# A change to a kernel

A Trainium2 kernel in Tile for eight cores. Each change is traced through the code before it is run; then its result is given, and at the end why.

## The inputs

From the reference program:

~~~python
kernel_name = 'mk_conv_preact_d1_conv_nchw128_1e71f8'
~~~

The reference program's inputs, by name, type and shape, before any split over the cores:

~~~text
x: bfloat16 [1, 128, 224, 224]
L0_conv_b_rel_table: bfloat16 [169, 4]
L0_conv_b_qkv_w: bfloat16 [384, 128]
L0_conv_b_proj_w: bfloat16 [128, 128]
L0_conv_b_proj_b: bfloat16 [128]
L0_conv_b_ln_g: bfloat16 [128]
L0_conv_b_ln_b: bfloat16 [128]
L0_conv_b_fc1_w: bfloat16 [512, 128]
L0_conv_b_fc1_b: bfloat16 [512]
L0_conv_b_fc2_w: bfloat16 [128, 512]
L0_conv_b_fc2_b: bfloat16 [128]
L0_conv_g_rel_table: bfloat16 [3969, 4]
L0_conv_g_qkv_w: bfloat16 [384, 128]
L0_conv_g_proj_w: bfloat16 [128, 128]
L0_conv_g_proj_b: bfloat16 [128]
L0_conv_g_ln_g: bfloat16 [128]
L0_conv_g_ln_b: bfloat16 [128]
L0_conv_g_fc1_w: bfloat16 [512, 128]
L0_conv_g_fc1_b: bfloat16 [512]
L0_conv_g_fc2_w: bfloat16 [128, 512]
L0_conv_g_fc2_b: bfloat16 [128]
~~~

## The kernel

This version passes the check below. Parts that the changes do not touch are left out, as marked.

~~~python
import numpy as np
import concourse.bass as bass
from concourse import mybir
BF = mybir.dt.bfloat16
F32 = mybir.dt.float32
AF = mybir.ActivationFunctionType
OP = mybir.AluOpType
ET = mybir.EngineType
ALL = [list(range(8))]
SQ = float(np.sqrt(32.0))
NF = 6272
SH = 25.0
LIM = 60.0
def input_shard_spec():
    return {}
def kernel(tc, ins, outs):
    nc = tc.nc
    act, vec, pool, pe, sp = nc.scalar, nc.vector, nc.gpsimd, nc.tensor, nc.sync
    pid = nc.partition_id()
    act.preload_act_table_set("natural_log_exp_and_others")
    W = {k[8:]: v for k, v in ins.items() if k != "x"}
    xf = ins["x"][:, :, :, :].rearrange("o c h w -> (o c) (h w)")
    xu = xf.rearrange("p (c u) -> p c u", u=392)
    of = outs[0][:, :, :, :].rearrange("o c h w -> (o c) (h w)")
# ... lines 25 to 33 left out
    blk[113:] = 0.0
    dlt = np.zeros((128, 49))
    for p in range(49):
        dlt[p, p] = dlt[64 + p, p] = -1.0
    aug = np.zeros((128, 1))
    aug[32] = aug[64] = 1.0
    cdat = np.concatenate([eye, eye - 1.0 / 128, np.tile(np.eye(32)[::-1], (4, 1)), np.ones((128, 32)),
                           np.full((128, 1), 1.0 / 128), np.zeros((128, 31)), flip, blk, dlt, -eye, aug, np.kron(np.eye(4), np.eye(32)[::-1]), np.kron(np.eye(2), np.ones((64, 64)))], 1)
# ... lines 42 to 48 stand in the diff
    R1 = nc.dram_tensor("R1", [8, 128, 128 * 28], BF)
    open_pools = []
    def enter(cm):
        open_pools.append(cm)
        return cm.__enter__()
    cst = enter(tc.tile_pool(name="cst", bufs=1))
    S_pool = enter(tc.tile_pool(name="S", bufs=2, space=bass.MemoryType.PSUM))
    A_pool = enter(tc.tile_pool(name="A", bufs=2, space=bass.MemoryType.PSUM))
    M_pool = enter(tc.tile_pool(name="M", bufs=2, space=bass.MemoryType.PSUM))
    def mt():
        return M_pool.tile([128, 512], F32, name="mt")
    def at():
        return A_pool.tile([128, 512], F32, name="at")
    def st():
        return S_pool.tile([128, 2, 512], F32, name="st")
    cb = cst.tile([128, 1042], BF, name="cb")
    gr = cst.tile([128, 128], F32, name="gr")
    ident, cmat, i4, ones = cb[:, 0:128], cb[:, 128:256], cb[:, 256:288], cb[:, 288:320]
    inv = cb[:, 320:321]
    flp = cb[:, 352:480]
# ... lines 69 to 106 stand in the diff
        act.dma_start(out=pw[:], in_=W[pf + "_proj_w"][:, :])
        f1 = wp.tile([128, 4, 128], BF, name="f1" + pf)
        act.dma_start(out=f1[:], in_=W[pf + "_fc1_w"][:, :].rearrange("(j e) i -> e j i", j=4))
        f2 = wp.tile([128, 512], BF, name="f2" + pf)
        act.dma_start(out=f2[:], in_=W[pf + "_fc2_w"][:, :])
        v = wp.tile([128, 4], BF, name="v" + pf)
        for i, n in enumerate(["_proj_b", "_ln_g", "_ln_b", "_fc2_b"]):
# ... lines 114 to 119 stand in the diff
        pe.matmul(ps[:, 384:512], pw[:], cmat, start=True, stop=True)
        w4 = cst.tile([128, 4, 128], BF, name="w4" + pf)
        vec.tensor_copy(w4[:], ps[:].rearrange("p (j f) -> p j f", j=4))
        r["q"], r["k"], r["v"], r["p"] = (w4[:, j, :] for j in range(4))
        ps = mt()
        for j in range(4):
            pe.matmul(ps[:, j * 128:(j + 1) * 128], f2[:, j * 128:(j + 1) * 128], ident, start=True, stop=True)
        w2t = wp.tile([128, 4, 128], BF, name="w2t" + pf)
        vec.tensor_copy(w2t[:], ps[:].rearrange("p (j f) -> p j f", j=4))
        ps = mt()
# ... lines 130 to 142 left out
        vec.tensor_scalar(out=tf[:, 1, :], in0=tf[:, 0, :], scalar1=gf[:, 1:2], scalar2=None, op0=OP.mult)
# ... lines 144 to 148 left out
        on = wp.tile([128, 128], BF, name="on" + pf)
# ... lines 150 to 153 left out
            vec.tensor_scalar(out=bc[:, i, :], in0=on[:], scalar1=s, scalar2=None, op0=OP.mult)
        pc = ps[:, 256:384]
        pe.matmul(pc, bc[:, 0, :], nhl[:, 0, :], start=True, stop=False)
        pe.matmul(pc, bc[:, 0, :], nhl[:, 1, :], start=False, stop=False)
        for j in range(4):
            pe.matmul(pc, bc[:, 2 + j, :], w2t[:, j, :], start=False, stop=False)
        pe.matmul(pc, bc[:, 1, :], ident, start=False, stop=True)
        cr = cst.tile([128, 128], F32, name="cr" + pf)
# ... lines 162 to 379 stand in the diff
            return cm.__enter__()
        p2 = enter2(tc.tile_pool(name="p2", bufs=1))
        kvp = enter2(tc.tile_pool(name="kvp", bufs=4))
        kv1 = enter2(tc.tile_pool(name="kv1", bufs=2))
# ... lines 384 to 391 stand in the diff
            Wq2 = p2.tile([128, 35, 32], BF, name="Wq2")
            Wf = rp.tile([128, 63 * 32], BF, name="Wf", bufs=1)
            for h in range(4):
                sp.dma_start(out=Wf[32 * h:32 * h + 32, :].rearrange("p (u j) -> p u j", j=32), in_=bass.AP(Ts[:].tensor, h * 3969, [[1, 32], [63, 63], [1, 32]]))
            vec.tensor_copy(Wk[:].rearrange("p u j -> p (u j)"), Wf[:, bass.ds(half * 512, 1504)])
            vec.tensor_copy(Wk2[:].rearrange("p u j -> p (u j)"), Wf[:, bass.ds(pid * 128, 1120)])
            Wg = rp.tile([128, 63 * 32], BF, name="Wg", bufs=1)
# ... lines 399 to 406 stand in the diff
                        yflat[:, bass.ds(arow * 112 + half * 3584, 3584)].rearrange("p (r b j) -> p r j b", r=16, b=7))
        Y0 = p2.tile([128, 7, 1024], BF, name="Y0")
        for r in range(2):
            vec.tensor_copy(Y0[:].rearrange("p b (r j) -> p r b j", r=32)[:, 16 * r:16 * r + 16],
                            yflat[:, bass.ds(arow * 112 + 3584 * r, 3584)].rearrange("p (r b j) -> p r b j", r=16, b=7))
        xr1 = zo1 = p2.tile([128, 128, 28], BF, name="zo1")
        sp.dma_start(out=xr1[:], in_=xu[:, :, bass.ds(pid * 28, 28)])
# ... lines 414 to 435 left out
        def g_v(src, vt):
            for t in range(2):
# ... lines 438 to 441 left out
                dst, sr = vt[:, t * 4:t * 4 + 4, :], ps[:].rearrange("p (j f) -> p j f", j=4)
# ... lines 443 to 451 left out
        def g_sq(kt):
            sq = rp.tile([128, 2, 1024], BF, name="ksq", bufs=1)
# ... lines 454 to 456 left out
        def g_rep(kt, sq, rep):
# ... lines 458 to 476 left out
            src = r1
            for n, dst in ((256, sq[:, :, 512:768]), (128, rep)):
# ... lines 479 to 486 left out
                src = dst
        def g_shift(kt, rep, qa, n, qt, proj, wq):
# ... lines 489 to 491 left out
            for qb in range(0, nb, 1 if exact else 2):
                if exact:
                    mx = rp.tile([128, 4, 2], F32, name="mx2")
                    for h in range(4):
                        hp, hh = h // 2, h % 2
# ... lines 497 to 548 left out
        def rowkv(a):
            yt = ytp.tile([128, 20, 8, 49], BF, name="Yt")
# ... lines 551 to 573 left out
            with tc.collective(replica_groups=ALL, shared_outs=[KV[a][:, :, :]], sems=1) as cc:
                (s0,) = cc.sems
                cc.remote_dma_broadcast_einops(KV[a][:, :, :], kv[:], remote_sem=s0, repeat="R p f -> S R p f")
                cc.wait_inc(s0, 16, acquire=[KV[a][:, :, :]])
# ... lines 578 to 605 left out
            yc = rp.tile([128, 512], BF, name="yc")
            act.activation(yc[:, :n], ps[:, :n], AF.Identity, bias=wg["cb"][:])
            sq = rp.tile([128, 512], BF, name="sq")
# ... lines 609 to 614 left out
            rs = rp.tile([128, 8], F32, name="rs")
# ... lines 616 to 624 left out
        def tail1():
            for c in range(7):
                def emit(j, pz, rs, c=c):
                    u = c * 4 + j
                    vec.scalar_tensor_tensor(out=zo1[:, :, u], in0=pz, scalar=rs, in1=xr1[:, :, u], op0=OP.mult, op1=OP.add)
                yield from g_tail(O2[:, c * 512:(c + 1) * 512], Yq1[:, c * 512:(c + 1) * 512], 512, emit)
            with tc.collective(replica_groups=ALL, shared_outs=[R1[:, :, :]], sems=1) as cc:
                (s0,) = cc.sems
                cc.remote_dma_broadcast_einops(R1[:, :, :], zo1[:].rearrange("p c u -> p (c u)"), remote_sem=s0, repeat="R p f -> S R p f")
                cc.wait_inc(s0, 16, acquire=[R1[:, :, :]])
# ... lines 635 to 650 left out
        def tail2(a):
# ... lines 652 to 654 left out
                def emit(j, pz, rs, c0=c0):
                    u = c0 // 128 + j
                    vec.scalar_tensor_tensor(out=zo[:, :, u], in0=pz, scalar=rs, in1=d["xr"][:, :, u], op0=OP.mult, op1=OP.add)
# ... lines 658 to 660 left out
            with tc.collective(replica_groups=ALL, shared_outs=[land], sems=1) as cc:
                (s0,) = cc.sems
                cc.remote_dma_broadcast_einops(land, zf, remote_sem=s0, repeat="R p f -> S p R f" if a == 2 else "R p f -> S R p f")
                cc.wait_inc(s0, 16, acquire=[land])
# ... lines 665 to 675 left out
        def emit_S(g, hp):
# ... lines 677 to 693 left out
            P = pp.tile([128, 2, 512], BF, name="P2")
# ... lines 695 to 699 left out
        def emit_AV(g):
            ph, b, k = groups[g]
            Ps = [state.pop((g, 0)), state.pop((g, 1))]
            if ph == 0:
                if k == 0:
                    state["av"] = (at(), at())
                av, sm = state["av"]
# ... lines 707 to 711 left out
                if k == 7:
                    lr = rp.tile([128, 512], F32, name="lr", bufs=1)
# ... lines 714 to 716 left out
                    rr = rp.tile([128, 512], BF, name="rr")
# ... lines 718 to 720 left out
            else:
# ... lines 722 to 726 left out
                av = state["av"]
                vt = wins2[b][1]
                for j in range(4):
                    kb = 4 * k + 3 - j
                    for isum in range(2):
                        for h in range(4):
                            pe.matmul(av[32 * h:32 * h + 32, isum * 128:isum * 128 + 128], ones if isum else vt[:, kb, 32 * h:32 * h + 32],
                                      Ps[h // 2][:, h % 2, j * 128:(j + 1) * 128], start=(k == 0 and j == 0 and isum == 0), stop=(k == 1 and j == 3 and isum == 1),
                                      tile_position=(0, 32 * h))
                if k == 1:
                    lr = rp.tile([128, 512], F32, name="lr", bufs=1)
# ... lines 738 to 740 left out
                    rr = rp.tile([128, 512], BF, name="rr")
# ... lines 742 to 744 left out
        jobs = []
# ... lines 746 to 757 left out
        def slot(g, left):
            act_j = sorted((j for j in jobs if j[0] <= g), key=lambda j: j[1])
            cum = 0
            rate = 0
            for j in act_j:
                cum += j[2]
                n = max((j[1] - g - 1) * 3 + left, 1)
                rate = max(rate, -(-cum // n))
            for _ in range(rate):
                live = [j for j in act_j if j[2] > 0]
                if not live:
                    break
                j = next((x for x in live if lock and x is lock[0]), live[0])
                cur[0] = j
                j[2] -= 1
                try:
                    next(j[3])
                except StopIteration:
                    j[2] = 0
                if j[2] == 0:
                    for _ in j[3]:
                        pass
                    jobs.remove(j)
        NG = len(groups)
        with tc.manual_schedule(engines={ET.PE, ET.Activation, ET.DVE}):
# ... lines 783 to 802 left out
            if not exact:
                vec.tensor_reduce(out=fm[:, 0:1], in_=flg[:], op=OP.max, axis=mybir.AxisListType.X)
                with tc.collective(replica_groups=ALL, shared_outs=[fa[:]], sems=1) as cc:
                    (s0,) = cc.sems
                    cc.remote_dma_broadcast_einops(fa[:], fm[:], remote_sem=s0, repeat="R p f -> S p R f")
                    cc.wait_inc(s0, 16, acquire=[fa[:]])
            for _ in tail2(2):
                pass
            for _ in out2(1):
                pass
        for cm in reversed(pools2):
            cm.__exit__(None, None, None)
    fm = cst.tile([128, 4], F32, name="fm")
    vec.memset(fm[:], 0.0)
    fa = cst.tile([128, 8, 4], F32, name="fa")
# ... lines 818 to 832 stand in the diff
~~~

## The check

Each version is built for the chip and then run in the instruction-level simulator with its race detector on. The run must end, and the outputs must be finite and agree with the reference within bounds. A version can fail by a data race, a semaphore race, a deadlock, NaN or inf, wrong values, a read of memory that it has not written, or a refusal by the build. The simulator fills memory that was never written with NaN and refuses most reads of bytes that still belong to an earlier tile. Tile gives a tile its slot at its first write; tiles of one tag take their slots in the order in which the code first writes them, while other ready work may be reordered; a deadlock over slots is found when the kernel is built.

## Change 1, to the kernel above

~~~diff
--- before.py
+++ after.py
@@ -42,7 +42,6 @@
     c_bf = nc.inline_tensor(cdat.astype(ml_dtypes.bfloat16), name="c_bf")
     c_gr = nc.inline_tensor(grp, name="c_gr")
     Ts = nc.dram_tensor("Ts", [4 * 63 * 63], BF)
-    YT = nc.dram_tensor("YT", [128, 7840], BF)
     G2 = [nc.dram_tensor(f"G2_{a}", [8, 128, 980], BF) for a in range(3)]
     KV = [nc.dram_tensor(f"KV_{a}", [8, 128, 3328], BF) for a in range(3)]
     R2 = [nc.dram_tensor(f"R2_{a}", [8, 128, 896], BF) for a in range(2)]
@@ -69,38 +68,13 @@
     flp4, blk64 = cb[:, 786:914], cb[:, 914:1042]
     blk2, dl49, nident = cb[:, 480:608], cb[:, 608:657], cb[:, 657:785]
     ytp = enter(tc.tile_pool(name="ytp", bufs=1))
-    y1c = tc.tile_pool(name="y1p", bufs=1)
-    y1p = y1c.__enter__()
-    Y1 = y1p.tile([128, 128, 49], BF, name="Y1")
-    s1 = tc.tile_pool(name="s1", bufs=1)
-    s1c = s1
-    s1 = s1.__enter__()
-    s1r = tc.tile_pool(name="s1r", bufs=3)
-    s1rc = s1r
-    s1r = s1r.__enter__()
-    xo = s1.tile([128, NF], BF, name="xo")
-    for p in range(4):
-        sp.dma_start(out=xo[:, p * 1568:(p + 1) * 1568], in_=xf[:, bass.ds(pid * NF + p * 1568, 1568)])
+    wplc = tc.tile_pool(name="wpl", bufs=1)
+    wpl = wplc.__enter__()
     act.dma_start(out=cb[:], in_=c_bf[:, :])
     act.dma_start(out=gr[:], in_=c_gr[:, :])
-    nch = 16
-    stt = s1.tile([128, nch, vec.BN_STATS_DIM], F32, name="stt")
-    for i in range(nch):
-        vec.bn_stats(stt[:, i, :], xo[:, i * 392:(i + 1) * 392])
-    mv = s1.tile([128, 2], F32, name="mv")
-    vec.bn_aggr(mv[:], stt[:])
-    mine = s1.tile([128, 2], F32, name="mine")
-    vec.tensor_copy(mine[:, 0:1], mv[:, 0:1])
-    vec.scalar_tensor_tensor(out=mine[:, 1:2], in0=mv[:, 0:1], scalar=mv[:, 0:1], in1=mv[:, 1:2], op0=OP.mult, op1=OP.add)
-    every = s1.tile([128, 8, 2], F32, name="every")
-    with tc.collective(replica_groups=ALL, shared_outs=[every[:]], sems=1) as cc:
-        (rs,) = cc.sems
-        cc.remote_dma_broadcast_einops(every[:], mine[:], remote_sem=rs, repeat="R p f -> S p R f")
-        cc.wait_inc(rs, 16, acquire=[every[:]])
     eps5 = cst.tile([128, 1], F32, name="eps5")
     vec.memset(eps5[:], 1e-5)
-    def prep(pf, wp):
-        r = {}
+    def load_w(pf, wp):
         wn = wp.tile([128, 3, 128], BF, name="wn" + pf)
         act.dma_start(out=wn[:], in_=W[pf + "_qkv_w"][:, :].rearrange("(j o) i -> o j i", j=3))
         pw = wp.tile([128, 128], BF, name="pw" + pf)
@@ -114,6 +88,9 @@
             act.dma_start(out=v[:, i:i + 1], in_=W[pf + n][:].rearrange("(p o) -> p o", o=1))
         b1 = wp.tile([128, 4], BF, name="b1" + pf)
         act.dma_start(out=b1[:], in_=W[pf + "_fc1_b"][:].rearrange("(j p) -> p j", j=4))
+        return wn, pw, f1, f2, v, b1
+    def prep(pf, wp, wn, pw, f1, f2, v, b1):
+        r = {}
         ps = mt()
         for j in range(3):
             pe.matmul(ps[:, j * 128:(j + 1) * 128], wn[:, j, :], ident, start=True, stop=True)
@@ -162,218 +139,371 @@
         vec.tensor_copy(cr[:], pc)
         r["c"] = cr
         return r
-    wb = prep("b", s1)
+    gs = cst.tile([128, 6], F32, name="gs")
     tb = W["b_rel_table"][:, :].tensor
-    braw = s1.tile([128, 49, 4], BF, name="braw")
-    vec.memset(braw[:], 0.0)
-    for w in range(2):
-        for i1 in range(7):
-            src = bass.AP(tb, i1 * 52, [[52, 7], [4, 7], [1, 28]])
-            pool.dma_start(out=braw[64 * w:64 * w + 49, 7 * i1:7 * i1 + 7, :].rearrange("p a h -> p (a h)"), in_=src)
-    B1 = s1.tile([128, 4, 8, 49], BF, name="B1")
-    B1t = s1.tile([128, 4, 8, 49], BF, name="B1t")
-    for i in range(8):
-        pool.tensor_copy(B1[:, :, i, :], braw[:].rearrange("p q h -> p h q"))
-        pool.tensor_copy(B1t[:, :, i, :], braw[:, ::-1, :].rearrange("p q h -> p h q"))
-    ps = mt()
-    pe.matmul(ps[:, 0:16], gr[:], every[:].rearrange("p r f -> p (r f)"), start=True, stop=True)
-    gs = s1.tile([128, 6], F32, name="gs")
-    vec.tensor_reduce(out=gs[:, 0:2], in_=ps[:, 0:16].rearrange("p (r f) -> p f r", f=2), op=OP.add, axis=mybir.AxisListType.X)
-    vec.tensor_mul(gs[:, 2:3], gs[:, 0:1], gs[:, 0:1])
-    vec.tensor_sub(gs[:, 2:3], gs[:, 1:2], gs[:, 2:3])
-    act.activation(gs[:, 3:4], gs[:, 2:3], AF.Ln, bias=eps5[:])
-    act.activation(gs[:, 4:5], gs[:, 3:4], AF.Exp, scale=-0.5)
-    vec.scalar_tensor_tensor(out=gs[:, 5:6], in0=gs[:, 0:1], scalar=-1.0, in1=gs[:, 4:5], op0=OP.mult, op1=OP.mult)
-    xn = s1.tile([128, NF + 512], BF, name="xn")
-    pool.memset(xn[:, NF:], 0.0)
-    for p in range(4):
-        src = xo[:, p * 1568:(p + 1) * 1568].rearrange("c (i q j) -> c i j q", i=7, q=32)
-        dst = xn[:, p * 1568:(p + 1) * 1568].rearrange("c (i j q) -> c i j q", i=7, j=7)
-        if p == 1 or p == 3:
-            act.activation(dst, src, AF.Identity, bias=gs[:, 5:6], scale=gs[:, 4:5])
-        else:
-            vec.tensor_scalar(out=dst, in0=src, scalar1=gs[:, 4:5], scalar2=gs[:, 5:6], op0=OP.mult, op1=OP.add)
-    qT = s1.tile([128, NF + 512], BF, name="qT")
-    pool.memset(qT[:, NF:], 0.0)
-    kT = s1.tile([128, NF + 512], BF, name="kT")
-    pool.memset(kT[:, NF:], 0.0)
-    V1 = s1.tile([128, 64, 128], BF, name="V1")
-    chunks = [(i * 512, min(512, NF - i * 512)) for i in range(13)]
-    for c0, n in chunks:
-        ps = mt()
-        pe.matmul(ps[:, :n], wb["q"], xn[:, c0:c0 + n], start=True, stop=True)
-        vec.tensor_scalar(out=qT[:, c0:c0 + n], in0=ps[:, :n], scalar1=SQ, scalar2=None, op0=OP.mult)
-        ps = mt()
-        pe.matmul(ps[:, :n], wb["k"], xn[:, c0:c0 + n], start=True, stop=True)
-        act.copy(kT[:, c0:c0 + n], ps[:, :n])
-    for g in range(16):
-        ps = mt()
-        for j in range(4):
-            for w in range(2):
-                pr = g * 4 + j
-                p, q = pr // 16, 2 * (pr % 16) + w
-                b0 = p * 1568 + q
-                pe.matmul(ps[64 * w:64 * w + 64, j * 128:(j + 1) * 128], xn[:, b0:b0 + 32 * 63 + 1:32], wb["v"], start=True, stop=True,
-                          tile_position=(0, 64 * w))
-        dst = V1[:, g * 4:g * 4 + 4, :]
-        src = ps[:].rearrange("p (j f) -> p j f", j=4)
-        if g % 2:
-            act.copy(dst, src)
-        else:
-            vec.tensor_copy(dst, src)
-    wg = prep("g", s1)
-    wa = {}
-    for nm in "qk":
-        t = cst.tile([128, 2, 128], BF, name="wa" + nm)
-        pool.memset(t[:], 0.0)
-        v = wg[nm].rearrange("p (a b) -> p a b", a=2)
-        vec.tensor_scalar(out=t[:, :, 0:32], in0=v[:, :, 0:32], scalar1=SQ if nm == "q" else 1.0, scalar2=None, op0=OP.mult)
-        vec.tensor_scalar(out=t[:, :, 96:128], in0=v[:, :, 32:64], scalar1=SQ if nm == "q" else 1.0, scalar2=None, op0=OP.mult)
-        wa[nm] = t
-    one32 = cst.tile([128, 1], F32, name="one32")
-    vec.tensor_copy(one32[:], cb[:, 785:786])
-    tiny = cst.tile([128, 1], F32, name="tiny")
-    vec.memset(tiny[:], 1e-37)
     half = pid % 2
     arow = pid // 2
-    tn = s1.tile([63, 63, 4], BF, name="tn")
-    act.dma_start(out=tn[:], in_=W["g_rel_table"][:, :].rearrange("(u v) h -> u v h", u=63))
-    tt = s1.tile([63, 4, 63], BF, name="tt")
-    pool.tensor_copy(tt[:], tn[:].rearrange("u v h -> u h v"))
-    act.dma_start(out=Ts[:].rearrange("(h u v) -> u h v", h=4, u=63), in_=tt[:])
-    bm = s1.tile([63, 2], F32, name="bm")
-    vec.tensor_reduce(out=bm[:, 0:1], in_=tt[:].rearrange("u h v -> u (h v)"), op=OP.max, axis=mybir.AxisListType.X)
-    vec.tensor_reduce(out=bm[:, 1:2], in_=tt[:].rearrange("u h v -> u (h v)"), op=OP.min, axis=mybir.AxisListType.X)
-    bmb = s1.tile([63, 2, 128], BF, name="bmb")
-    pb = mt()
+    wb, wg, wa, raww = {}, {}, {}, {}
+    one32 = cst.tile([128, 1], F32, name="one32")
+    tiny = cst.tile([128, 1], F32, name="tiny")
+    flg = cst.tile([128, 48], F32, name="flg")
+    nbm = cst.tile([128, 1], F32, name="nbm")
     bex = cst.tile([128, 2], F32, name="bex")
-    for i, op in ((0, OP.max), (1, OP.min)):
-        vec.tensor_scalar(out=bmb[:, i, :], in0=ones[0:63, 0:1].to_broadcast([63, 128]), scalar1=bm[:, i:i + 1], scalar2=None, op0=OP.mult)
-        pe.matmul(pb[:, 64 * i:64 * i + 63], bmb[:, i, :], ident[0:63, 0:63], start=True, stop=True)
-        vec.tensor_reduce(out=bex[:, i:i + 1], in_=pb[:, 64 * i:64 * i + 63], op=op, axis=mybir.AxisListType.X)
-    flg = cst.tile([128, 32], F32, name="flg")
-    vec.memset(flg[:], 0.0)
-    vec.tensor_sub(flg[:, 31:32], bex[:, 0:1], bex[:, 1:2])
-    nbm = cst.tile([128, 1], F32, name="nbm")
-    vec.tensor_scalar(out=nbm[:], in0=bex[:, 0:1], scalar1=-1.0, scalar2=None, op0=OP.mult)
     EB = [cst.tile([128, 4, 44, 32], BF, name="E1"), cst.tile([128, 4, 32, 32], BF, name="E2")]
-    for h in range(4):
-        raw = s1r.tile([128, 60, 32], BF, name="ebraw", bufs=1)
-        for r2 in range(4):
-            sp.dma_start(out=raw[32 * r2:32 * r2 + 32, :, :], in_=bass.AP(Ts[:].tensor, h * 3969 + (3 - r2) * 63, [[1, 32], [63, 60], [1, 32]]))
-        e = s1r.tile([128, 1920], BF, name="ebf", bufs=1)
-        for c0 in range(0, 1920, 480):
+    tn = wpl.tile([63, 63, 4], BF, name="tn")
+    def load_weights():
+        for pf in "bg":
+            raww[pf] = load_w(pf, wpl)
+        act.dma_start(out=tn[:], in_=W["g_rel_table"][:, :].rearrange("(u v) h -> u v h", u=63))
+    def setup_weights():
+        wb.update(prep("b", wpl, *raww["b"]))
+        wg.update(prep("g", wpl, *raww["g"]))
+        for nm in "qk":
+            t = cst.tile([128, 2, 128], BF, name="wa" + nm)
+            pool.memset(t[:], 0.0)
+            v = wg[nm].rearrange("p (a b) -> p a b", a=2)
+            vec.tensor_scalar(out=t[:, :, 0:32], in0=v[:, :, 0:32], scalar1=SQ if nm == "q" else 1.0, scalar2=None, op0=OP.mult)
+            vec.tensor_scalar(out=t[:, :, 96:128], in0=v[:, :, 32:64], scalar1=SQ if nm == "q" else 1.0, scalar2=None, op0=OP.mult)
+            wa[nm] = t
+        vec.tensor_copy(one32[:], cb[:, 785:786])
+        vec.memset(tiny[:], 1e-37)
+        tt = wpl.tile([63, 4, 63], BF, name="tt")
+        pool.tensor_copy(tt[:], tn[:].rearrange("u v h -> u h v"))
+        act.dma_start(out=Ts[:].rearrange("(h u v) -> u h v", h=4, u=63), in_=tt[:])
+        bm = wpl.tile([63, 2], F32, name="bm")
+        vec.tensor_reduce(out=bm[:, 0:1], in_=tt[:].rearrange("u h v -> u (h v)"), op=OP.max, axis=mybir.AxisListType.X)
+        vec.tensor_reduce(out=bm[:, 1:2], in_=tt[:].rearrange("u h v -> u (h v)"), op=OP.min, axis=mybir.AxisListType.X)
+        bmb = wpl.tile([63, 2, 128], BF, name="bmb")
+        pb = mt()
+        for i, op in ((0, OP.max), (1, OP.min)):
+            vec.tensor_scalar(out=bmb[:, i, :], in0=ones[0:63, 0:1].to_broadcast([63, 128]), scalar1=bm[:, i:i + 1], scalar2=None, op0=OP.mult)
+            pe.matmul(pb[:, 64 * i:64 * i + 63], bmb[:, i, :], ident[0:63, 0:63], start=True, stop=True)
+            vec.tensor_reduce(out=bex[:, i:i + 1], in_=pb[:, 64 * i:64 * i + 63], op=op, axis=mybir.AxisListType.X)
+        vec.memset(flg[:], 0.0)
+        vec.tensor_sub(flg[:, 31:32], bex[:, 0:1], bex[:, 1:2])
+        vec.tensor_scalar(out=nbm[:], in0=bex[:, 0:1], scalar1=-1.0, scalar2=None, op0=OP.mult)
+    def stage1(exact):
+        y1c = tc.tile_pool(name="y1p", bufs=1)
+        y1p = y1c.__enter__()
+        Y1 = y1p.tile([128, 128, 49], BF, name="Y1")
+        s1c = tc.tile_pool(name="s1", bufs=1)
+        s1 = s1c.__enter__()
+        s1rc = tc.tile_pool(name="s1r", bufs=3)
+        s1r = s1rc.__enter__()
+        xo = s1.tile([128, NF], BF, name="xo")
+        for p in range(4):
+            sp.dma_start(out=xo[:, p * 1568:(p + 1) * 1568], in_=xf[:, bass.ds(pid * NF + p * 1568, 1568)])
+        if not exact:
+            load_weights()
+            stt = s1.tile([128, 16, vec.BN_STATS_DIM], F32, name="stt")
+            for i in range(16):
+                vec.bn_stats(stt[:, i, :], xo[:, i * 392:(i + 1) * 392])
+            mv = s1.tile([128, 2], F32, name="mv")
+            vec.bn_aggr(mv[:], stt[:])
+            mine = s1.tile([128, 2], F32, name="mine")
+            vec.tensor_copy(mine[:, 0:1], mv[:, 0:1])
+            vec.scalar_tensor_tensor(out=mine[:, 1:2], in0=mv[:, 0:1], scalar=mv[:, 0:1], in1=mv[:, 1:2], op0=OP.mult, op1=OP.add)
+            every = s1.tile([128, 8, 2], F32, name="every")
+            with tc.collective(replica_groups=ALL, shared_outs=[every[:]], sems=1) as cc:
+                (rs,) = cc.sems
+                cc.remote_dma_broadcast_einops(every[:], mine[:], remote_sem=rs, repeat="R p f -> S p R f")
+                cc.wait_inc(rs, 16, acquire=[every[:]])
+            setup_weights()
             ps = mt()
-            pe.matmul(ps[:, :480], flp4, raw[:].rearrange("p u j -> p (u j)")[:, c0:c0 + 480], start=True, stop=True)
-            act.activation(e[:, c0:c0 + 480], ps[:, :480], AF.Exp, bias=nbm[:])
-        vec.tensor_copy(EB[0][:, h, :, :].rearrange("p u j -> p (u j)"), e[:, bass.ds(half * 512, 1408)])
-        vec.tensor_copy(EB[1][:, h, :, :].rearrange("p u j -> p (u j)"), e[:, bass.ds(pid * 128, 1024)])
-    O1 = s1.tile([128, NF], BF, name="O1")
-    for p in range(4):
-        for hr in range(2):
-            av = [at(), at()]
-            sm = [mt(), mt()]
-            dm = []
-            for hp in range(2):
+            pe.matmul(ps[:, 0:16], gr[:], every[:].rearrange("p r f -> p (r f)"), start=True, stop=True)
+            vec.tensor_reduce(out=gs[:, 0:2], in_=ps[:, 0:16].rearrange("p (r f) -> p f r", f=2), op=OP.add, axis=mybir.AxisListType.X)
+            vec.tensor_mul(gs[:, 2:3], gs[:, 0:1], gs[:, 0:1])
+            vec.tensor_sub(gs[:, 2:3], gs[:, 1:2], gs[:, 2:3])
+            act.activation(gs[:, 3:4], gs[:, 2:3], AF.Ln, bias=eps5[:])
+            act.activation(gs[:, 4:5], gs[:, 3:4], AF.Exp, scale=-0.5)
+            vec.scalar_tensor_tensor(out=gs[:, 5:6], in0=gs[:, 0:1], scalar=-1.0, in1=gs[:, 4:5], op0=OP.mult, op1=OP.mult)
+        xn = s1.tile([128, NF + 512], BF, name="xn")
+        pool.memset(xn[:, NF:], 0.0)
+        for p in range(4):
+            src = xo[:, p * 1568:(p + 1) * 1568].rearrange("c (i q j) -> c i j q", i=7, q=32)
+            dst = xn[:, p * 1568:(p + 1) * 1568].rearrange("c (i j q) -> c i j q", i=7, j=7)
+            if p == 1 or p == 3:
+                act.activation(dst, src, AF.Identity, bias=gs[:, 5:6], scale=gs[:, 4:5])
+            else:
+                vec.tensor_scalar(out=dst, in0=src, scalar1=gs[:, 4:5], scalar2=gs[:, 5:6], op0=OP.mult, op1=OP.add)
+        qT = s1.tile([128, NF + 512], BF, name="qT")
+        pool.memset(qT[:, NF:], 0.0)
+        kT = s1.tile([128, NF + 512], BF, name="kT")
+        pool.memset(kT[:, NF:], 0.0)
+        V1 = s1.tile([128, 64, 128], BF, name="V1")
+        O1 = s1.tile([128, NF], BF, name="O1")
+        chunks = [(i * 512, min(512, NF - i * 512)) for i in range(13)]
+        def qk(c):
+            c0, n = chunks[c]
+            ps = mt()
+            pe.matmul(ps[:, :n], wb["q"], xn[:, c0:c0 + n], start=True, stop=True)
+            vec.tensor_scalar(out=qT[:, c0:c0 + n], in0=ps[:, :n], scalar1=SQ, scalar2=None, op0=OP.mult)
+            ps = mt()
+            pe.matmul(ps[:, :n], wb["k"], xn[:, c0:c0 + n], start=True, stop=True)
+            act.copy(kT[:, c0:c0 + n], ps[:, :n])
+            yield
+        def vg(g):
+            ps = mt()
+            for j in range(4):
+                for w in range(2):
+                    pr = g * 4 + j
+                    b0 = pr // 16 * 1568 + 2 * (pr % 16) + w
+                    pe.matmul(ps[64 * w:64 * w + 64, j * 128:(j + 1) * 128], xn[:, b0:b0 + 32 * 63 + 1:32], wb["v"], start=True, stop=True,
+                              tile_position=(0, 64 * w))
+            dst = V1[:, g * 4:g * 4 + 4, :]
+            src = ps[:].rearrange("p (j f) -> p j f", j=4)
+            if g % 2:
+                act.copy(dst, src)
+            else:
+                vec.tensor_copy(dst, src)
+            yield
+        def tail(c):
+            c0, n = chunks[c]
+            nj = n // 128
+            ps = mt()
+            pe.matmul(ps[:, :n], wb["p"], O1[:, c0:c0 + n], start=True, stop=False)
+            pe.matmul(ps[:, :n], cmat, xn[:, c0:c0 + n], start=False, stop=True)
+            yc = s1r.tile([128, 512], BF, name="yc")
+            act.activation(yc[:, :n], ps[:, :n], AF.Identity, bias=wb["cb"][:])
+            sq = s1r.tile([128, 512], BF, name="sq")
+            (vec if c > 8 else pool).tensor_mul(sq[:, :n], yc[:, :n], yc[:, :n])
+            yield
+            pv = mt()
+            for j in range(nj):
+                pe.matmul(pv[:, j:j + 1], sq[:, j * 128:(j + 1) * 128], inv, start=True, stop=True)
+            rs = s1r.tile([128, 8], F32, name="rs")
+            act.activation(rs[:, 0:nj], pv[:, 0:nj], AF.Ln, bias=eps5[:])
+            act.activation(rs[:, 4:4 + nj], rs[:, 0:nj], AF.Exp, scale=-0.5)
+            yield
+            pz = mt()
+            for j in range(nj):
+                for t in range(2):
+                    pe.matmul(pz[:, j * 128:(j + 1) * 128], yc[:, j * 128:(j + 1) * 128], wb["m"][:, t, :], start=(t == 0), stop=(t == 1))
+            for j in range(nj):
+                vec.scalar_tensor_tensor(out=Y1[:, :, c0 // 128 + j], in0=pz[:, j * 128:(j + 1) * 128], scalar=rs[:, 4 + j:5 + j], in1=wb["c"][:], op0=OP.mult, op1=OP.add)
+            yield
+        braw = s1.tile([128, 49, 4], BF, name="braw")
+        vec.memset(braw[:], 0.0)
+        for w in range(2):
+            for i1 in range(7):
+                src = bass.AP(tb, i1 * 52, [[52, 7], [4, 7], [1, 28]])
+                pool.dma_start(out=braw[64 * w:64 * w + 49, 7 * i1:7 * i1 + 7, :].rearrange("p a h -> p (a h)"), in_=src)
+        if exact:
+            B1 = s1.tile([128, 4, 8, 49], BF, name="B1")
+            B1t = s1.tile([128, 4, 8, 49], BF, name="B1t")
+            for i in range(8):
+                pool.tensor_copy(B1[:, :, i, :], braw[:].rearrange("p q h -> p h q"))
+                pool.tensor_copy(B1t[:, :, i, :], braw[:, ::-1, :].rearrange("p q h -> p h q"))
+            for f, n in ((qk, 13), (vg, 16)):
+                for c in range(n):
+                    for _ in f(c):
+                        pass
+            for p in range(4):
+                for hr in range(2):
+                    av = [at(), at()]
+                    sm = [mt(), mt()]
+                    dm = []
+                    for hp in range(2):
+                        S = st()
+                        for hh in range(2):
+                            pe.matmul(S[:, hh, 0:392], ident, B1t[:, 2 * hp + hh, :, :].rearrange("p i t -> p (i t)"), start=True, stop=False)
+                        for i in range(8):
+                            for w in range(2):
+                                b0 = p * 1568 + 16 * hr + 2 * i + w
+                                for hh in range(2):
+                                    h = 2 * hp + hh
+                                    pe.matmul(S[64 * w:64 * w + 64, hh, i * 49:(i + 1) * 49], qT[32 * h:32 * h + 32, b0:b0 + 32 * 63 + 1:32],
+                                              kT[32 * h:32 * h + 32, b0:b0 + 32 * 48 + 1:32], start=False, stop=(i == 7), tile_position=(32 * h, 64 * w))
+                        mx = s1r.tile([128, 16], BF, name="mx1")
+                        vec.tensor_reduce(out=mx[:].rearrange("p (a i) -> p a i", a=2), in_=S[:, :, 0:392].rearrange("p a (i t) -> p a i t", t=49), op=OP.max, axis=mybir.AxisListType.X)
+                        d = s1r.tile([128, 16, 49], BF, name="dm1")
+                        vec.tensor_tensor(out=d[:], in0=mx[:].unsqueeze(2).to_broadcast([128, 16, 49]), in1=dl49.unsqueeze(1).to_broadcast([128, 16, 49]), op=OP.mult)
+                        dm.append(d)
+                    for hp in range(2):
+                        S = st()
+                        for hh in range(2):
+                            pe.matmul(S[:, hh, 0:392], blk2, dm[hp][:, 8 * hh:8 * hh + 8, :].rearrange("p i t -> p (i t)"), start=True, stop=False)
+                            pe.matmul(S[:, hh, 0:392], flp, B1[:, 2 * hp + hh, :, :].rearrange("p i t -> p (i t)"), start=False, stop=False)
+                        for i in range(8):
+                            for w in range(2):
+                                b0 = p * 1568 + 16 * hr + 2 * i + w
+                                for hh in range(2):
+                                    h = 2 * hp + hh
+                                    sl = slice(b0, b0 + 32 * 48 + 1, 32)
+                                    pe.matmul(S[64 * w:64 * w + 64, hh, i * 49:(i + 1) * 49], kT[32 * h:32 * h + 32, b0:b0 + 32 * 63 + 1:32], qT[32 * h:32 * h + 32, sl],
+                                              start=False, stop=(i == 7), tile_position=(32 * h, 64 * w))
+                        P = s1r.tile([128, 2, 392], BF, name="P1")
+                        act.activation(P[:], S[:, :, 0:392], AF.Exp)
+                        for i in range(8):
+                            for w in range(2):
+                                for hh in range(2):
+                                    h = 2 * hp + hh
+                                    pe.matmul(av[w][32 * h:32 * h + 32, i * 49:(i + 1) * 49], V1[64 * w:64 * w + 49, p * 16 + hr * 8 + i, 32 * h:32 * h + 32],
+                                              P[64 * w:64 * w + 49, hh, i * 49:(i + 1) * 49], start=True, stop=True, tile_position=(64 * w, 32 * h))
+                        for w in range(2):
+                            for hh in range(2):
+                                h = 2 * hp + hh
+                                pe.matmul(sm[w][32 * h:32 * h + 32, 0:392], ones[64 * w:64 * w + 49, :], P[64 * w:64 * w + 49, hh, :], start=True, stop=True,
+                                          tile_position=(64 * w, 32 * h))
+                    for w in range(2):
+                        lr = s1r.tile([128, 392], F32, name="lr")
+                        act.activation(lr[:], sm[w][:, 0:392], AF.Ln)
+                        rr = s1r.tile([128, 392], F32, name="rr")
+                        act.activation(rr[:], lr[:], AF.Exp, scale=-1.0)
+                        dst = O1[:, p * 1568:(p + 1) * 1568].rearrange("c (t q) -> c t q", q=32)[:, :, 16 * hr + w:16 * hr + 16:2].rearrange("c t i -> c i t")
+                        vec.tensor_tensor(out=dst, in0=av[w][:, 0:392].rearrange("c (i t) -> c i t", i=8),
+                                          in1=rr[:].rearrange("c (i t) -> c i t", i=8), op=OP.mult)
+            for c in range(13):
+                for _ in tail(c):
+                    pass
+        else:
+            bt = s1.tile([128, 676], BF, name="bt")
+            pool.dma_start(out=bt[:], in_=bass.AP(tb, 0, [[0, 128], [1, 676]]))
+            bx = s1.tile([128, 2], F32, name="bx")
+            vec.tensor_reduce(out=bx[:, 0:1], in_=bt[:], op=OP.max, axis=mybir.AxisListType.X)
+            vec.tensor_reduce(out=bx[:, 1:2], in_=bt[:], op=OP.min, axis=mybir.AxisListType.X)
+            vec.tensor_sub(flg[:, 32:33], bx[:, 0:1], bx[:, 1:2])
+            nb1 = s1.tile([128, 1], F32, name="nb1")
+            vec.tensor_scalar(out=nb1[:], in0=bx[:, 0:1], scalar1=-1.0, scalar2=None, op0=OP.mult)
+            ps = mt()
+            pe.matmul(ps[:, 0:196], flp, braw[:].rearrange("p q h -> p (q h)"), start=True, stop=True)
+            Eb = s1.tile([128, 2, 2, 4, 49], BF, name="Eb")
+            es = s1.tile([128, 196], BF, name="es")
+            act.activation(es[:], ps[:, 0:196], AF.Exp, bias=nb1[:])
+            for i in range(4):
+                vec.tensor_copy(Eb[:, :, :, i, :], es[:].rearrange("p (q b a) -> p a b q", b=2, a=2))
+            acc = s1.tile([128, 392], F32, name="acc")
+            pool.memset(acc[:], 0.0)
+            def etab(h):
+                raw = s1r.tile([128, 60, 32], BF, name="ebraw", bufs=2)
+                for r2 in range(4):
+                    sp.dma_start(out=raw[32 * r2:32 * r2 + 32, :, :], in_=bass.AP(Ts[:].tensor, h * 3969 + (3 - r2) * 63, [[1, 32], [63, 60], [1, 32]]))
+                yield
+                e = s1r.tile([128, 1920], BF, name="ebf", bufs=1)
+                for c0 in range(0, 1920, 480):
+                    ps = mt()
+                    pe.matmul(ps[:, :480], flp4, raw[:].rearrange("p u j -> p (u j)")[:, c0:c0 + 480], start=True, stop=True)
+                    act.activation(e[:, c0:c0 + 480], ps[:, :480], AF.Exp, bias=nbm[:])
+                    yield
+                vec.tensor_copy(EB[0][:, h, :, :].rearrange("p u j -> p (u j)"), e[:, bass.ds(half * 512, 1408)])
+                vec.tensor_copy(EB[1][:, h, :, :].rearrange("p u j -> p (u j)"), e[:, bass.ds(pid * 128, 1024)])
+                yield
+            Pst = {}
+            def sc(n):
+                p, q4 = n // 4, n % 4
                 S = st()
-                for hh in range(2):
-                    pe.matmul(S[:, hh, 0:392], ident, B1t[:, 2 * hp + hh, :, :].rearrange("p i t -> p (i t)"), start=True, stop=False)
-                for i in range(8):
+                for hp in range(2):
+                    for i in range(4):
+                        for w in range(2):
+                            b0 = p * 1568 + 8 * q4 + 2 * i + w
+                            for hh in range(2):
+                                h = 2 * hp + hh
+                                o = (hp * 4 + i) * 49
+                                pe.matmul(S[64 * w:64 * w + 64, hh, o:o + 49], kT[32 * h:32 * h + 32, b0:b0 + 32 * 63 + 1:32],
+                                          qT[32 * h:32 * h + 32, b0:b0 + 32 * 48 + 1:32], start=True, stop=True, tile_position=(32 * h, 64 * w))
+                P = s1r.tile([128, 2, 392], BF, name="P1")
+                act.activation(P[:], S[:, :, 0:392], AF.Exp, bias=-SH)
+                vec.tensor_mul(P[:], P[:], Eb[:].rearrange("p a b i q -> p a (b i q)"))
+                Pst[n] = P
+            def avn(n):
+                p, q4 = n // 4, n % 4
+                P = Pst.pop(n)
+                X = [at(), at()]
+                for i in range(4):
                     for w in range(2):
-                        b0 = p * 1568 + 16 * hr + 2 * i + w
-                        for hh in range(2):
-                            h = 2 * hp + hh
-                            pe.matmul(S[64 * w:64 * w + 64, hh, i * 49:(i + 1) * 49], qT[32 * h:32 * h + 32, b0:b0 + 32 * 63 + 1:32],
-                                      kT[32 * h:32 * h + 32, b0:b0 + 32 * 48 + 1:32], start=False, stop=(i == 7), tile_position=(32 * h, 64 * w))
-                mx = s1r.tile([128, 16], BF, name="mx1")
-                vec.tensor_reduce(out=mx[:].rearrange("p (a i) -> p a i", a=2), in_=S[:, :, 0:392].rearrange("p a (i t) -> p a i t", t=49), op=OP.max, axis=mybir.AxisListType.X)
-                d = s1r.tile([128, 16, 49], BF, name="dm1")
-                vec.tensor_tensor(out=d[:], in0=mx[:].unsqueeze(2).to_broadcast([128, 16, 49]), in1=dl49.unsqueeze(1).to_broadcast([128, 16, 49]), op=OP.mult)
-                dm.append(d)
-            for hp in range(2):
-                S = st()
-                for hh in range(2):
-                    pe.matmul(S[:, hh, 0:392], blk2, dm[hp][:, 8 * hh:8 * hh + 8, :].rearrange("p i t -> p (i t)"), start=True, stop=False)
-                    pe.matmul(S[:, hh, 0:392], flp, B1[:, 2 * hp + hh, :, :].rearrange("p i t -> p (i t)"), start=False, stop=False)
-                for i in range(8):
-                    for w in range(2):
-                        b0 = p * 1568 + 16 * hr + 2 * i + w
-                        for hh in range(2):
-                            h = 2 * hp + hh
-                            sl = slice(b0, b0 + 32 * 48 + 1, 32)
-                            pe.matmul(S[64 * w:64 * w + 64, hh, i * 49:(i + 1) * 49], kT[32 * h:32 * h + 32, b0:b0 + 32 * 63 + 1:32], qT[32 * h:32 * h + 32, sl],
-                                      start=False, stop=(i == 7), tile_position=(32 * h, 64 * w))
-                P = s1r.tile([128, 2, 392], BF, name="P1")
-                act.activation(P[:], S[:, :, 0:392], AF.Exp)
-                for i in range(8):
-                    for w in range(2):
-                        for hh in range(2):
-                            h = 2 * hp + hh
-                            pe.matmul(av[w][32 * h:32 * h + 32, i * 49:(i + 1) * 49], V1[64 * w:64 * w + 49, p * 16 + hr * 8 + i, 32 * h:32 * h + 32],
-                                      P[64 * w:64 * w + 49, hh, i * 49:(i + 1) * 49], start=True, stop=True, tile_position=(64 * w, 32 * h))
+                        for h in range(4):
+                            o = (h // 2 * 4 + i) * 49
+                            pe.matmul(X[w][32 * h:32 * h + 32, i * 49:(i + 1) * 49], V1[64 * w:64 * w + 49, p * 16 + q4 * 4 + i, 32 * h:32 * h + 32],
+                                      P[64 * w:64 * w + 49, h % 2, o:o + 49], start=True, stop=True, tile_position=(64 * w, 32 * h))
                 for w in range(2):
-                    for hh in range(2):
-                        h = 2 * hp + hh
-                        pe.matmul(sm[w][32 * h:32 * h + 32, 0:392], ones[64 * w:64 * w + 49, :], P[64 * w:64 * w + 49, hh, :], start=True, stop=True,
-                                  tile_position=(64 * w, 32 * h))
-            for w in range(2):
-                lr = s1r.tile([128, 392], F32, name="lr")
-                act.activation(lr[:], sm[w][:, 0:392], AF.Ln)
-                rr = s1r.tile([128, 392], F32, name="rr")
+                    for h in range(4):
+                        pe.matmul(X[w][32 * h:32 * h + 32, 196:392], ones[64 * w:64 * w + 49, :], P[64 * w:64 * w + 49, h % 2, h // 2 * 196:h // 2 * 196 + 196],
+                                  start=True, stop=True, tile_position=(64 * w, 32 * h))
+                lr = s1r.tile([128, 2, 196], F32, name="lr")
+                for w in range(2):
+                    act.activation(lr[:, w, :], X[w][:, 196:392], AF.Ln, bias=tiny[:])
+                rr = s1r.tile([128, 2, 196], BF, name="rr")
                 act.activation(rr[:], lr[:], AF.Exp, scale=-1.0)
-                dst = O1[:, p * 1568:(p + 1) * 1568].rearrange("c (t q) -> c t q", q=32)[:, :, 16 * hr + w:16 * hr + 16:2].rearrange("c t i -> c i t")
-                vec.tensor_tensor(out=dst, in0=av[w][:, 0:392].rearrange("c (i t) -> c i t", i=8),
-                                  in1=rr[:].rearrange("c (i t) -> c i t", i=8), op=OP.mult)
-    def tail(wt, Osl, rsl, n, rp, emit):
-        nj = n // 128
-        ps = mt()
-        pe.matmul(ps[:, :n], wt["p"], Osl, start=True, stop=False)
-        pe.matmul(ps[:, :n], cmat, rsl, start=False, stop=True)
-        yc = rp.tile([128, 512], BF, name="yc")
-        vec.tensor_scalar(out=yc[:, :n], in0=ps[:, :n], scalar1=wt["cb"][:], scalar2=None, op0=OP.add)
-        sq = rp.tile([128, 512], BF, name="sq")
-        vec.tensor_mul(sq[:, :n], yc[:, :n], yc[:, :n])
-        pv = mt()
-        for j in range(nj):
-            pe.matmul(pv[:, j:j + 1], sq[:, j * 128:(j + 1) * 128], inv, start=True, stop=True)
-        rs = rp.tile([128, 8], F32, name="rs")
-        act.activation(rs[:, 0:nj], pv[:, 0:nj], AF.Ln, bias=eps5[:])
-        act.activation(rs[:, 4:4 + nj], rs[:, 0:nj], AF.Exp, scale=-0.5)
-        pz = mt()
-        for j in range(nj):
-            for t in range(2):
-                pe.matmul(pz[:, j * 128:(j + 1) * 128], yc[:, j * 128:(j + 1) * 128], wt["m"][:, t, :], start=(t == 0), stop=(t == 1))
-        for j in range(nj):
-            emit(j, pz[:, j * 128:(j + 1) * 128], rs[:, 4 + j:5 + j])
-    for c0, n in chunks:
-        def emit1(j, pz, rs, c0=c0):
-            vec.scalar_tensor_tensor(out=Y1[:, :, c0 // 128 + j], in0=pz, scalar=rs, in1=wb["c"][:], op0=OP.mult, op1=OP.add)
-        tail(wb, O1[:, c0:c0 + n], xn[:, c0:c0 + n], n, s1r, emit1)
-    s1rc.__exit__(None, None, None)
-    s1c.__exit__(None, None, None)
-    y2c = tc.tile_pool(name="y2p", bufs=1)
-    y2p = y2c.__enter__()
-    Ysend = y2p.tile([128, 8, 20, 49], BF, name="Ysend")
-    for s in range(8):
-        eng = (vec.tensor_copy, pool.tensor_copy, act.copy)[s % 3]
-        eng(Ysend[:, s, :, :], Y1[:, 18 * (s // 2):18 * (s // 2) + 20, :])
-    Yr = y2p.tile([128, 8, 980], BF, name="Yr")
-    Yt = ytp.tile([128, 20, 8, 49], BF, name="Yt")
-    with tc.collective(replica_groups=ALL, shared_outs=[Yr[:]] + [g[:, :, :] for g in G2], sems=4) as cc:
-        sems = cc.sems
-        cc.remote_dma_broadcast_einops(Yr[:], Ysend[:].rearrange("p s c u -> p s (c u)"), remote_sem=sems[0], rearrange="R p S f -> S p R f")
-        for i, cs in enumerate((73, 91, 108)):
-            cc.remote_dma_broadcast_einops(G2[i][:, :, :], Y1[:, cs:cs + 20, :].rearrange("p c u -> p (c u)"), remote_sem=sems[1 + i], repeat="R p f -> S R p f")
-        cc.wait_inc(sems[0], 16, acquire=[Yr[:]])
-        for i in range(3):
-            cc.wait_inc(sems[1 + i], 16, acquire=[G2[i][:, :, :]])
-    for r in range(8):
-        eng = (vec.tensor_copy, pool.tensor_copy, act.copy)[r % 3]
-        eng(Yt[:, :, r, :], Yr[:, r, :].rearrange("p (c u) -> p c u", u=49))
-    sp.dma_start(out=YT[:, :], in_=Yt[:].rearrange("p c r u -> p (c r u)"))
-    y2c.__exit__(None, None, None)
-    y1c.__exit__(None, None, None)
-    def stage2(exact):
+                for w in range(2):
+                    dst = O1[:, p * 1568:(p + 1) * 1568].rearrange("c (t q) -> c t q", q=32)[:, :, 8 * q4 + w:8 * q4 + 8:2].rearrange("c t i -> c i t")
+                    vec.tensor_tensor(out=dst, in0=X[w][:, 0:196].rearrange("c (i t) -> c i t", i=4),
+                                      in1=rr[:, w, :].rearrange("c (i t) -> c i t", i=4), op=OP.mult)
+                lf = lr[:].rearrange("p w q -> p (w q)")
+                t = s1r.tile([128, 392], F32, name="lr4", bufs=2)
+                pool.tensor_mul(t[:], lf, lf)
+                pool.tensor_mul(t[:], t[:], t[:])
+                pool.tensor_tensor(out=acc[:], in0=acc[:], in1=t[:], op=OP.add)
+            jobs = []
+            for c in range(4, 13):
+                jobs.append([0, 4 if c < 8 else 8 if c < 11 else 12, 1, qk(c)])
+            for g in range(16):
+                jobs.append([max(g - 1, 0), g + 1, 1, vg(g)])
+            for c in range(13):
+                b = min(c // 3, 3)
+                jobs.append([4 * b + 5, 4 * b + 9, 3, tail(c)])
+            for h in range(4):
+                jobs.append([0, 8 + 2 * h, 6, etab(h)])
+            def slot(g, left):
+                act_j = sorted((j for j in jobs if j[0] <= g), key=lambda j: j[1])
+                cum = rate = 0
+                for j in act_j:
+                    cum += j[2]
+                    rate = max(rate, -(-cum // max((j[1] - g - 1) * 2 + left, 1)))
+                for _ in range(rate):
+                    live = [j for j in act_j if j[2] > 0]
+                    if not live:
+                        break
+                    j = live[0]
+                    j[2] -= 1
+                    next(j[3], None)
+                    if j[2] == 0:
+                        for _ in j[3]:
+                            pass
+                        jobs.remove(j)
+            with tc.manual_schedule(engines={ET.PE, ET.Activation, ET.DVE}):
+                for c in range(4):
+                    for _ in qk(c):
+                        pass
+                for n in range(16):
+                    sc(n)
+                    slot(n, 2)
+                    if n:
+                        avn(n - 1)
+                    slot(n, 1)
+                avn(15)
+                live = [j[3] for j in sorted(jobs, key=lambda j: j[1])]
+                run = []
+                while live or run:
+                    if live and len(run) < 3:
+                        run.append(live.pop(0))
+                    run = [j for j in run if next(j, 0) is None]
+                vec.tensor_reduce(out=flg[:, 33:34], in_=acc[:], op=OP.max, axis=mybir.AxisListType.X)
+                vec.tensor_scalar(out=flg[:, 33:34], in0=flg[:, 33:34], scalar1=LIM ** -3, scalar2=None, op0=OP.mult)
+        s1rc.__exit__(None, None, None)
+        s1c.__exit__(None, None, None)
+        y2c = tc.tile_pool(name="y2p", bufs=1)
+        y2p = y2c.__enter__()
+        Ysend = y2p.tile([128, 8, 20, 49], BF, name="Ysend")
+        for s in range(8):
+            eng = (vec.tensor_copy, pool.tensor_copy, act.copy)[s % 3]
+            eng(Ysend[:, s, :, :], Y1[:, 18 * (s // 2):18 * (s // 2) + 20, :])
+        Yr = y2p.tile([128, 8, 980], BF, name="Yr")
+        Yt = ytp.tile([128, 20, 8, 49], BF, name="Yt")
+        with tc.collective(replica_groups=ALL, shared_outs=[Yr[:]] + [g[:, :, :] for g in G2], sems=4) as cc:
+            sems = cc.sems
+            cc.remote_dma_broadcast_einops(Yr[:], Ysend[:].rearrange("p s c u -> p s (c u)"), remote_sem=sems[0], rearrange="R p S f -> S p R f")
+            for i, cs in enumerate((73, 91, 108)):
+                cc.remote_dma_broadcast_einops(G2[i][:, :, :], Y1[:, cs:cs + 20, :].rearrange("p c u -> p (c u)"), remote_sem=sems[1 + i], repeat="R p f -> S R p f")
+            cc.wait_inc(sems[0], 16, acquire=[Yr[:]])
+            for i in range(3):
+                cc.wait_inc(sems[1 + i], 16, acquire=[G2[i][:, :, :]])
+        for r in range(8):
+            eng = (vec.tensor_copy, act.copy)[r in (1, 4)]
+            eng(Yt[:, :, r, :], Yr[:, r, :].rearrange("p (c u) -> p c u", u=49))
+        y2c.__exit__(None, None, None)
+        y1c.__exit__(None, None, None)
+        return Yt
+    def stage2(exact, Yt0):
         pools2 = []
         def enter2(cm):
             pools2.append(cm)
@@ -384,8 +514,6 @@
         pp = enter2(tc.tile_pool(name="pp", bufs=7))
         rp = enter2(tc.tile_pool(name="rp", bufs=2))
         if exact:
-            Yt0 = ytp.tile([128, 20, 8, 49], BF, name="Yt")
-            sp.dma_start(out=Yt0[:].rearrange("p c r u -> p (c r u)"), in_=YT[:, :])
             Wk = p2.tile([128, 47, 32], BF, name="Wk")
             Wk2 = p2.tile([128, 35, 32], BF, name="Wk2")
             Wq = p2.tile([128, 47, 32], BF, name="Wq")
@@ -399,8 +527,6 @@
             pool.tensor_copy(Wg[:], Wf[:, ::-1])
             vec.tensor_copy(Wq[:].rearrange("p u j -> p (u j)"), Wg[:, bass.ds((half * -512) + 512, 1504)])
             vec.tensor_copy(Wq2[:].rearrange("p u j -> p (u j)"), Wg[:, bass.ds((pid * -128) + 896, 1120)])
-        else:
-            Yt0 = Yt
         yflat = Yt0[:].rearrange("p c r u -> p (c r u)")
         Yq1 = p2.tile([128, 3584], BF, name="Yq1")
         vec.tensor_copy(Yq1[:].rearrange("p (r j b) -> p r j b", r=16, j=32),
@@ -818,15 +944,17 @@
     fr = cst.tile([128, 128], BF, name="fr")
     f1 = cst.tile([128, 2], F32, name="f1")
     fi = cst.tile([1, 1], mybir.dt.int32, name="fi")
-    stage2(False)
+    y = stage1(False)
+    wplc.__exit__(None, None, None)
+    stage2(False, y)
     vec.tensor_reduce(out=f1[:, 0:1], in_=fa[:], op=OP.max, axis=mybir.AxisListType.XY)
-    vec.tensor_scalar(out=f1[:, 1:2], in0=f1[:, 0:1], scalar1=LIM, scalar2=None, op0=OP.is_gt)
+    vec.tensor_scalar(out=f1[:, 1:2], in0=f1[:, 0:1], scalar1=LIM, scalar2=None, op0=OP.is_le)
     vec.tensor_scalar(out=fr[:], in0=ones[:, 0:1].to_broadcast([128, 128]), scalar1=f1[:, 1:2], scalar2=None, op0=OP.mult)
     ps = mt()
     pe.matmul(ps[:, 0:1], fr[:], ones[:, 0:1], start=True, stop=True)
-    vec.tensor_copy(fi[:], ps[0:1, 0:1])
+    vec.tensor_scalar(out=fi[:], in0=ps[0:1, 0:1], scalar1=-1.0, scalar2=128.0, op0=OP.mult, op1=OP.add)
     redo = nc.values_load(fi[0:1, 0:1], min_val=0, max_val=128)
     with tc.If(redo > 0):
-        stage2(True)
+        stage2(True, stage1(True))
     for cm in reversed(open_pools):
         cm.__exit__(None, None, None)
~~~

### Trace

1. Hunks in order:
   - `YT` in DRAM is removed.
   - Pools `y1p`, `s1`, `s1r` move into `stage1`. A new pool `wpl` holds raw weights, and `prep` splits into `load_w` and `prep`.
   - `gs`, `one32`, `tiny`, `flg`, `nbm`, `bex` and `EB` are created early in `cst`. `flg` goes from 32 to 48 columns.
   - `stage1(exact)` is new. Its exact arm keeps the old attention. Its fast arm is new: `Eb`, `acc`, `etab`, `sc`, `avn`, `slot`, `manual_schedule`.
   - `stage2` takes `Yt0` as an argument.
   - The flag test becomes `is_le`, with `128 - count`, and the redo runs both stages.

2. Lifetimes. Are values from `prep` still held after `wpl` closes? `w4` and `cr` are `cst` tiles. `wg` was already used by `stage2` after the old `s1` closed, so every returned entry it needed outlived its raw pool. `wb` comes from the same function with names suffixed by `pf`. `load_w` returns six tiles and `prep("b", wpl, *raww["b"])` takes exactly those six. Pools close as `s1r`, `s1`, `y2p`, `y1p`, then `wpl`, which is stack order. `gs` and `eps5` survive in `cst` for the exact pass.

3. `YT` readers. The only printed uses were the exact `sp.dma_start` and the store, and both are removed. `stage1` returns `Yt`, and `stage2(False, y)` and `stage2(True, stage1(True))` supply it. All eight `r` copies into `Yt` remain, with only their engines changed.

4. Column coverage of `qT` and `kT`. `sc(n)` reads `kT` up to `b0 + 2016`.
   - n=3: `b0` max is 31, end 2047, inside chunks 0 to 3, which are made before the loop.
   - n=7: 1568+31+2016 = 3615, chunk 7, deadline 4.
   - n=11: 3136+2047 = 5183, chunk 10, deadline 8.
   - n=15: 4704+2047 = 6751, chunk 12 plus the tail zeroed by `pool.memset(kT[:, NF:], 0.0)`, below 6784.

   Does `slot` really meet the deadlines? At g=3, left=1, the divisor is `(4-3-1)*2+1` = 1, so rate is at least the whole count due by 4. All are emitted before `sc(4)`. The same holds for 8 and 12.

5. `V1` and `O1`. `avn(n)` reads pairs 4n to 4n+3, which is `vg(n)`, deadline n+1. That finishes by `slot(n,1)` at the latest, and `avn(n)` comes in trip n+1. `vg(15)` finishes by g=15 at the latest, before the last `avn(15)`. `tail(2)` ends at column 1536, below 1568. It may start at g=5, after `avn(3)` in trip 4. `tail(5)` ends at 3072 < 3136 and starts at 9. `tail(8)` ends at 4608 < 4704 and starts at 13. `tail(9)` to `tail(12)` start at 17, so they run after `avn(15)`.

6. Generator counts. `qk` and `vg` yield once, `tail` three times, `etab` 1+4+1 = 6, matching the job entries. In the final loop `next(j, 0) is None` keeps a generator while it yields and drops it at the end.

7. Slots and deadlock.
   - Every `mt()` and `st()` is written and evacuated within one step.
   - `avn` takes both `A` slots and finishes both before the next call.
   - `Pst` holds at most two of three `P1` slots.
   - In the final loop `len(run) < 3` limits `yc` to three live tiles. A leaves in round four, and D enters in round five.
   - `etab` jobs run in deadline order without preempting one another, so `ebf` with one buffer is released before the next.
   - `lr` is also read by Pool, which waits on nothing later in the fixed order.

   Program order satisfies all of these, so no cycle appears. PSUM remains 4+2+2 = 8 banks.

8. Layout of the new scores. `o = (hp*4+i)*49`, at most 343+49 = 392. `Eb` is indexed (a, b, i, q), with a=hh and b=hp. `es` splits head as (b a), so h = 2b+a, matching `h = 2*hp+hh`. `flp` applied to `braw` gives the same flipped-key bias that the exact arm adds. All 128 partitions of `S` are written because each `w` covers 64 rows, so the `Exp` reads no unwritten PSUM. `braw` is zeroed before its DMAs, and the largest table element is 312+312+24+27 = 675 of 676.

9. `avn`. AV fills columns 0 to 195 and the sums fill 196 to 391, for all four 32-row head groups. Every matmul has `start=True, stop=True`, so a cleared bit in the same bank loses no partial sum. `X[w]` gives row tiles 0 and 64 separate tiles. The final multiply takes one PSUM input and one SBUF input. Pool touches only `lr`, `t` and `acc`, all in SBUF. Output columns `8*q4+w` step 2 give four windows, and both `w` over four `q4` fill all 32.

10. Row tiles in `sc`. Do different row tiles share a bank? Yes: `S[64*w:64*w+64, hh, o:o+49]` takes row 32*hh for hp=0 and row 64+32*hh for hp=1, in one bank and the same quadrants. The exact arm had a separate `S` per `hp`. The Trainium skill's PSUM page says software must keep different row tiles off one bank at the same time, and its language for TensorE promises only start and completion in order, which does not by itself exclude overlap. Between the two writers of one quadrant, hp=0 i=3 w=0 and hp=1 i=0 w=0, stand three other matmuls of 49 columns, so the exposure is one seam per `S`. The columns are disjoint, the accesses are on one queue, and nothing accumulates, so the values do not depend on it. Whether the detector reports a same-engine seam is not settled by the printed lines. It stays open as the main risk.

11. Numerics. Exp is taken at score minus 25, with bias factors at most 1. `Ln` has `tiny` added, so a zero sum gives about -85. `rr` is then about e^85, within bf16 range. `acc` sums 16 fourth powers, each up to about 5e7 at that floor, which is finite. Times 60^-3, one |lr| of 60 alone reaches 60, so weak or large rows set the flag. A score above about 113 would overflow. The inputs' scale is not printed, but the shift and limit constants already stood in the passing kernel.

12. Flag path. `flg` is zeroed in `setup_weights` before columns 32 and 33 are written, and `fm` reduces all of `flg[:]`. Good rows give 128 ones, so `fi` = 0; bad rows or NaN give 128. `fa` is shared by all cores, so each takes the same branch into the collectives.

13. Redo arm. `stage1(True)` reloads `xo` and `braw` and rebuilds `xn`, `qT`, `kT`, `V1`, using kept `gs` and `wb`. `B1` and `B1t` are written before use. Its `G2` collective declares `shared_outs` and acquires each piece. `Ts` is still written once, before every reader.

14. Weighing. Every new read has its writer earlier in the code, and slots and layouts close. The riskiest new access is the shared bank in `sc`. It closes for values through `start=True, stop=True` on disjoint columns, but not for the row-tile warning. Overflow in the shifted scores ranks next. The forecast is a pass, with a bank conflict as the leading alternative.

Verdict before the run: it passes the check (chance of passing: 71 in 100).

### Result

The version failed with a data race.

~~~text
concourse.bass_interp.WorkerRaceCondition: Worker process crashed during simulation: 1 (exit code 1), 2 (exit code 1), 3 (exit code 1), 4 (exit code 1), 5 (exit code 1), 6 (exit code 1), 7 (exit code 1), 8 (exit code 1)
Worker 1 raised bass_rust.PsumBankConflict: PSUM bank conflict (core 0): PE WRITE(st_431) and the earlier PE WRITE(st_431) both use PSUM bank 0, partitions 0-31, and nothing orders them: the earlier instruction is PE instruction #133 and engine PE is only synchronized with PE instructions through #107. PSUM collision: two Tensor Engine matmuls from different row tiles (stationary operands at SBUF partitions 0 and 64, tiling mode 32x64) write the same PSUM bank quadrant (partitions 0-63 and 0-63) without ordering. The PE array runs different row tiles of one tiling mode concurrently; on trn2 th [cut]
Prior Instruction I-444 :  PE Matmult out=[dt.float32@st_431_set+147:[[1024, 64], [1, 49]]] in=[dt.bfloat16@qT_364_set+6:[[6784, 32], [32, 49]], dt.bfloat16@kT_366_set+6:[[6784, 32], [32, 64]]] start_tensor_calc=True stop_tensor_calc=True tile_size=(32, 64) tile_position=(0, 0) ldweights=False  layer=timed_kernel
Current Instruction I-448 :  PE Matmult out=[dt.float32@st_431_set+196:[[1024, 64], [1, 49]]] in=[dt.bfloat16@qT_364_set+434176:[[6784, 32], [32, 49]], dt.bfloat16@kT_366_set+434176:[[6784, 32], [32, 64]]] start_tensor_calc=True stop_tensor_calc=True tile_size=(32, 64) tile_position=(64, 0) ldweights=False  layer=timed_kernel
Prior Instruction Traceback:
File "kernel.py", line 947, in kernel
y = stage1(False)
File "kernel.py", line 468, in stage1
sc(n)
File "kernel.py", line 402, in sc
pe.matmul(S[64 * w:64 * w + 64, hh, o:o + 49], kT[32 * h:32 * h + 32, b0:b0 + 32 * 63 + 1:32],
~~~

## Trying a fix

Step 10 found this fault: I-444 and I-448, both writing `st_431`, are its seam, with row tiles 0 and 64 in bank 0. A repair must keep `hp` row tiles in separate banks; one `st()` per `hp`, as in the exact arm, supplies that for both `hh` banks.

~~~diff
--- before.py
+++ after.py
@@ -392,6 +392,7 @@
             def sc(n):
                 p, q4 = n // 4, n % 4
-                S = st()
+                P = s1r.tile([128, 2, 392], BF, name="P1")
                 for hp in range(2):
+                    S = st()
                     for i in range(4):
                         for w in range(2):
@@ -399,9 +400,8 @@
                             for hh in range(2):
                                 h = 2 * hp + hh
-                                o = (hp * 4 + i) * 49
+                                o = i * 49
                                 pe.matmul(S[64 * w:64 * w + 64, hh, o:o + 49], kT[32 * h:32 * h + 32, b0:b0 + 32 * 63 + 1:32],
                                           qT[32 * h:32 * h + 32, b0:b0 + 32 * 48 + 1:32], start=True, stop=True, tile_position=(32 * h, 64 * w))
-                P = s1r.tile([128, 2, 392], BF, name="P1")
-                act.activation(P[:], S[:, :, 0:392], AF.Exp, bias=-SH)
+                    act.activation(P[:, :, hp * 196:hp * 196 + 196], S[:, :, 0:196], AF.Exp, bias=-SH)
                 vec.tensor_mul(P[:], P[:], Eb[:].rearrange("p a b i q -> p a (b i q)"))
                 Pst[n] = P
~~~

Each bank of each `S` now receives one row tile, `32 * (2 * hp + hh)`, and a reused slot waits for its `Exp`. The two `Exp` calls fill columns 0 to 195 and 196 to 391 of `P`, the layout that `Eb` and `avn` expect. No space is added, and each `S` is read before the slot's next write. `avn` already separates its row tiles by `w`. The remaining risk is a later numeric or race fault that the early stop hid. Chance of passing: 80 in 100.

The patched version passed the check.

The run confirms that one `S` per `hp` cures the fault, and no second fault showed; the patched version was not run on a chip. "A repair must keep" is too strong: a wait between the two row tiles would do too. The patch gives up the single `Exp` per `n`, and each `n` now takes two tiles of the `S` pool. No other printed place needs mending.

## Why change 1 failed

The Trainium skill's PSUM page gives the rule: software must order different row tiles of one tiling mode that write one bank quadrant. Queue order does not, and disjoint columns do not help. Before the change, `S = st()` inside `for hp in range(2)` kept the row tiles apart.

A chip is at risk too: that page records error 1004 for such writes at four or more fp32 columns, and these have 49. This very sequence on a chip: not run.

The trace in hindsight. Step 10 found the pair and then let it go: "The columns are disjoint, the accesses are on one queue, and nothing accumulates, so the values do not depend on it." That assumed a collision needs shared bytes. The PSUM page counts bank × quadrant, with a measured error for exactly two row tiles of one tiling mode. The step quoted the rule but not the measurement. Its remark that the printed lines do not settle the detector's view was fair: the check names a data race, but not a PSUM bank conflict.

"One seam per `S`" also undercounts: two banks (`hh`) and two column tiles (`w`) give four conflicting places. The three matmuls between are on other row or column tiles, and the TensorE page has such tiles start about 4 ns apart, so they are no fence.

Step 14 ranked this first yet forecast a pass. Its second risk, overflow of the shifted exponent, has the same `bias=-SH` in the patched version, which passed.

Step 12 also errs in a detail that did not decide the result: bad rows do not give 128 unless all are bad. The matmul sums `f1[:, 1:2]` over the partitions, so `fi` is the number of bad rows, and any count above 0 starts the redo.

To carry over. When a change merges matmul groups into one PSUM tile, list for each bank and 32-partition quadrant the row tiles in `tile_position` that write it. Two different ones of one tiling mode with neither a wait nor an explicit drain between them are a conflict, even on disjoint columns with `start=True, stop=True`.
